# A change to a kernel

A Trainium2 kernel in Tile. Each change is traced through the code before it is run; then its result is given, and at the end why.

## The inputs

From the reference program:

~~~python
kernel_name = 'mk_recurrent_d1_jaxref_r2_1e5ea2'
~~~

The reference program's inputs, by name, type and shape:

~~~text
L0_attn_x: float32 [16, 1024, 512]
L0_attn_W_el: float32 [512, 24]
L0_attn_b_el: float32 [24]
L0_attn_W_le: float32 [24, 512]
L0_attn_b_le: float32 [512]
L0_ffn_router_w: float32 [8, 512]
L0_ffn_expert_weights: float32 [8, 512, 512]
~~~

## The kernel

This version passes the check below. Parts that the changes do not touch are left out, as marked.

~~~python
import math
from contextlib import ExitStack
import concourse.bass as bass
import concourse.tile as tile
from concourse import mybir
from concourse._compat import with_exitstack
F32 = mybir.dt.float32
BF16 = mybir.dt.bfloat16
U32 = mybir.dt.uint32
U16 = mybir.dt.uint16
I32 = mybir.dt.int32
AF = mybir.ActivationFunctionType
ALU = mybir.AluOpType
AX = mybir.AxisListType
ET = mybir.EngineType
P = 128
PSUM = bass.MemoryType.PSUM
DRAM = bass.MemoryType.DRAM
NPAIR = 28
W0, W1, BIAS, MEAN, SCALE, TOKEN, BITS, META = range(8)
ENTRY = META
# ... lines 22 to 26 left out
def kernel_body(
# ... lines 28 to 38 left out
    out: bass.AP,
):
    nc = tc.nc
    E = x.shape[-1]
    H = E // 2
    NE = expert_w.shape[0]
    L = w_lat.shape[2] - NE
    KC = E // P
    TPT = 4
    BLK = TPT * P
    xf = x.rearrange("b s e -> (b s) e")
    of = out.rearrange("b s e -> (b s) e")
    N = xf.shape[0]
    NT = N // P
    NB = N // BLK
# ... lines 54 to 62 stand in the diff
    SOON = 80
    PARTS_OF = (30, NPURE - 30)
    assert PARTS_OF[0] <= SOON - NREST
    const = ctx.enter_context(tc.tile_pool(name="const", bufs=1))
    bt = ctx.enter_context(tc.tile_pool(name="bt", bufs=1))
    dram = ctx.enter_context(tc.tile_pool(name="dram", bufs=1, space=DRAM))
    lists = dram.tile([NPAIR * N, ENTRY], I32, name="lists")
    yd = dram.tile([N, E], F32, name="yd")
    ed = dram.tile([NITEM * P, E], F32, name="ed")
    ident = const.tile([P, P], F32, name="ident")
    ident_b = const.tile([P, P], BF16, name="ident_b")
    wle3 = const.tile([96, E], BF16, name="wle3")
    w_sb = const.tile([P, NE, KC, E], F32, name="w_sb")
    small = ctx.enter_context(tc.tile_pool(name="small", bufs=3))
    mid = ctx.enter_context(tc.tile_pool(name="mid", bufs=1))
    p1c = ctx.enter_context(tc.tile_pool(name="p1c", bufs=1))
    ps_g = ctx.enter_context(tc.tile_pool(name="ps_g", bufs=2, space=PSUM))
    own = ctx.enter_context(tc.tile_pool(name="own", bufs=1))
    p1 = ExitStack()
    xin = p1.enter_context(tc.tile_pool(name="xin", bufs=5))
# ... lines 83 to 91 stand in the diff
    ones_b = p1c.tile([P, P], BF16, name="ones_b")
    ones_f = p1c.tile([1, P], F32, name="ones_f")
    iota_e = p1c.tile([P, NE], F32, name="iota_e")
    cum = p1c.tile([P, NPAIR], BF16, name="cum")
    tok = p1c.tile([P, NT], I32, name="tok")
    eps = p1c.tile([P, 1], F32, name="eps")
# ... lines 98 to 108 left out
    steplo_r = row_sb[:, NPAIR : 2 * NPAIR]
    stephi_r = row_sb[:, 2 * NPAIR : 3 * NPAIR]
    bel_r = row_sb[:, 3 * NPAIR : 3 * NPAIR + L]
# ... lines 112 to 125 stand in the diff
    ht = sp.tile([TPT * L, TPT * 12], F32, name="ht")
    scales = (2, 4, 8, 16, 32)
    lx = [math.log(sc) for sc in scales]
    NS, HW = len(scales), 2 * E // P
# ... lines 130 to 138 stand in the diff
        nc.scalar.dma_start(
            out=row_sb,
            in_=rows.rearrange("(o n) -> o n", o=1).to_broadcast([P, rows.shape[0]]),
        )
        xts[2] = load_block(2)
# ... lines 144 to 156 stand in the diff
        g.memset(st.own, 0.0)
        for h in range(0, P, P // 2):
            g.memset(st.own[h : h + P // 2, h : h + P // 2], 1.0 / E)
        kf = sp.tile([P, KC + HW], F32, name="kf")
        v.tensor_copy(kf, ki)
        st.wide = sp.tile([P, NS - 1, HW], F32, name="wide")
        st.part = sp.tile([P, NS - 1, HW], F32, name="part")
        for i, sc in enumerate(scales[:-1]):
            n = float(sc * sc)
            v.tensor_scalar(st.wide[:, i, :], kf[:, KC:], n, None, ALU.is_lt)
            v.tensor_scalar(st.part[:, i, :], st.wide[:, i, :], 1.0 / n, None, ALU.mult)
        n = float(NS)
        den = n * sum(x_ * x_ for x_ in lx) - sum(lx) ** 2
        st.slope = sp.tile([P, NS], F32, name="slope")
        for i, x_ in enumerate(lx):
            v.memset(st.slope[:, i : i + 1], -(n * x_ - sum(lx)) / den)
        v.memset(eps, EPS)
        st.kf = kf[:, 0:KC]
    def arguments():
# ... lines 176 to 181 left out
        st.by1 = sp.tile([P, 2, KC], F32, name="by1")
        st.by0 = sp.tile([P, 2, KC], F32, name="by0")
        v.tensor_scalar(st.by1[:, 0, :], ka, 0.5, 1.0, ALU.mult, ALU.add)
        v.tensor_mul(st.by1[:, 1, :], ka, ka)
        v.tensor_scalar(st.by1[:, 1, :], st.by1[:, 1, :], 0.1, 1.0, ALU.mult, ALU.add)
        v.tensor_scalar(st.by0[:, 0, :], ka, -math.pi, None, ALU.add)
        v.tensor_scalar(st.by0[:, 1, :], ka, -1.0, -0.5 * math.pi, ALU.mult, ALU.add)
    def more_constants():
        v, g = nc.vector, nc.gpsimd
        g.iota(tok, pattern=[[BLK, NB], [1, TPT]], base=0, channel_multiplier=TPT)
        g.iota(ti, pattern=[[0, 1]], base=0, channel_multiplier=1)
        g.iota(qi, pattern=[[P, NITEM]], base=0, channel_multiplier=1)
        g.memset(ioff, 0)
        g.memset(ones_b, 1.0)
        g.memset(cum, 0.0)
# ... lines 197 to 202 stand in the diff
        sums = sp.tile([P, NS], F32, name="sums")
        every = head.unsqueeze(1)
        v.tensor_mul(cut, st.part, every.to_broadcast([P, NS - 1, HW]))
        v.tensor_reduce(sums[:, 0 : NS - 1], cut, AX.X, ALU.add)
        v.tensor_reduce(sums[:, NS - 1 :], head, AX.X, ALU.add)
        pm, pn = pys[0][:, 0, 0:NS], pys[1][:, 0, 0:NS]
        nc.tensor.matmul(
            pm[:, 0 : NS - 1], st.all, sums[:, 0 : NS - 1], start=True, stop=True
        )
        nc.tensor.matmul(pm[:, NS - 1 :], st.own, sums[:, NS - 1 :], start=True, stop=True)
        arguments()
        above = sp.tile([P, NS, HW], F32, name="above")
        v.tensor_tensor(
            above, every.to_broadcast([P, NS, HW]),
            pm.unsqueeze(2).to_broadcast([P, NS, HW]), ALU.is_gt,
        )
        v.tensor_mul(above[:, 0 : NS - 1, :], above[:, 0 : NS - 1, :], st.wide)
        cnt = sp.tile([P, NS], F32, name="cnt")
        v.tensor_reduce(cnt, above, AX.X, ALU.add)
# ... lines 222 to 229 stand in the diff
        v.scalar_tensor_tensor(ly, ly, 1.0, st.slope, ALU.mult, ALU.mult, accum_out=dim)
        v.tensor_scalar(dim, dim, 1.0, 2.0, ALU.max, ALU.min)
        d2 = sp.tile([P, 1], F32, name="d2")
        v.tensor_scalar(d2, dim, 0.2, None, ALU.mult)
        arg = sp.tile([P, 2, KC], F32, name="arg")
        v.tensor_scalar(arg, st.by1, d2, dim, ALU.add, ALU.mult)
        v.tensor_add(arg, arg, st.by0)
# ... lines 237 to 314 stand in the diff
            lambda: v.tensor_copy(ht_b, ht),
            lambda: v.tensor_copy(bit_i, bit_r),
            lambda: v.tensor_copy(ident_b, ident),
            lambda: v.tensor_copy(tri_b, tri),
            lambda: v.tensor_copy(base_b, base_r[0:1, :]),
            lambda: v.tensor_copy(tf, ti),
# ... lines 321 to 330 stand in the diff
        for k in (1, 2):
            ops += [
                lambda: v.tensor_sub(wh, wh, term),
                lambda: v.tensor_copy(term, wh),
                lambda k=k: kept(k),
            ]
# ... lines 337 to 344 stand in the diff
    ps_t = p1.enter_context(tc.tile_pool(name="ps_t", bufs=2, space=PSUM))
    ps_y = p1.enter_context(tc.tile_pool(name="ps_y", bufs=2, space=PSUM))
    pys = [ps_y.tile([P, 2, 512], F32, name=f"py{i}", bufs=1) for i in range(2)]
    recs = [p1c.tile([P, 2 * GT, META], F32, name=f"rec{i}") for i in range(4)]
# ... lines 349 to 353 left out
    class Group:
        pass
    groups = [Group() for _ in range(NG)]
# ... lines 357 to 471 stand in the diff
            k.bits = small.tile([P, GT, L], BF16, name="bits", bufs=2)
            nc.vector.tensor_tensor(
                k.bits, k.ex[:, :, 0:L], negb.unsqueeze(1).to_broadcast([P, GT, L]), ALU.is_gt
            )
        def turn_bits(h):
            if h == 0:
                k.bt = small.tile([TPT * L, GT // TPT, P], BF16, name="bt", bufs=2)
            pg = ps_g.tile([P, 512], F32, name="pg")[0 : TPT * L, 0:P]
            nc.tensor.matmul(
                pg, k.bits[:, h : h + TPT, :].rearrange("p j l -> p (j l)"), ident_b, start=True, stop=True
            )
            nc.scalar.copy(k.bt[:, h // TPT, :], pg)
        def syndrome():
            pg = ps_g.tile([P, 512], F32, name="pg")[:, 0 : GT * 12]
            k.pg = pg.rearrange("p (j n) -> p j n", n=12)
# ... lines 487 to 518 left out
    def route(n: int):
        t0, S = rounds[n]
        SN = [P, S, NE]
        st = Group()
        def new(name, shape, dt=F32):
            full = [P, {S: 2 * GT}.get(shape[1], shape[1])] + list(shape[2:])
            made = small.tile(full, dt, name=name, bufs=4 if name == "dst" else 1)
            return made[:, 0 : shape[1]]
        def wide(a):
# ... lines 528 to 530 left out
        def begin():
            s, j = t0 // GT, t0 % GT
            st.ex = groups[s].wide[:, j : j + S]
            st.rec = recs[(t0 // (2 * GT)) % 4][:, t0 % (2 * GT) : t0 % (2 * GT) + S, :]
            st.mx = st.m1 = new("mx", [P, S])
            v.tensor_reduce(st.mx, st.ex[:, :, L:X], AX.X, ALU.max)
            v.tensor_copy(st.rec.bitcast(I32)[:, :, TOKEN], tok[:, t0 : t0 + S])
# ... lines 538 to 541 left out
        def total():
            st.sm = new("sm", [P, S])
            st.den = new("den", [P, S])
            st.ch = small.tile([P, 2, S], F32, name="ch", bufs=1)
            st.wt = small.tile([P, 2, S], F32, name="wt2", bufs=1)
            v.tensor_reduce(st.sm, st.pb, AX.X, ALU.add)
# ... lines 548 to 597 left out
        A = S // 4
        def quads():
            st.q4 = small.tile([P, 4, NPAIR], BF16, name="q4", bufs=1)[:, 0:A]
            o4 = st.oh.rearrange("p (a b) k -> p a b k", b=4)
            two = small.tile([P, 4, 2, NPAIR], BF16, name="q2", bufs=1)[:, 0:A]
# ... lines 603 to 605 left out
            pr = ps_g.tile([P, 512], F32, name="pg")[:, 0 : S * NPAIR]
# ... lines 607 to 638 left out
        def where():
            st.dst = new("dst", [P, S], I32)
            with nc.allow_low_precision("whole numbers"):
                v.tensor_reduce(st.dst, st.pl, AX.X, ALU.add)
# ... lines 643 to 661 left out
        def swap():
            st.lo = new("lo", [P, S])
            v.tensor_tensor(st.lo, st.athot1, st.athot2, ALU.is_gt)
            v.tensor_sub(st.den, st.wt[:, 0, :], st.wt[:, 1, :])
        weights = [
            weigh,
            biases,
            lambda: v.tensor_add(st.rec[:, :, BIAS], st.ch[:, 0, :], st.ch[:, 1, :]),
            swap,
            lambda: v.tensor_mul(st.lo, st.lo, st.den),
            lambda: v.tensor_add(st.rec[:, :, W0], st.wt[:, 1, :], st.lo),
            lambda: v.tensor_sub(st.rec[:, :, W1], st.wt[:, 0, :], st.lo),
        ]
        ranks = [None, place, where]
        ranks += [lambda: scatters.extend(lambda j=j: scatter(j) for j in range(S))]
# ... lines 677 to 686 stand in the diff
    stats = [bt.tile([P, TOKEN, n], F32, name=f"stats{i}") for i, n in enumerate(PARTS_OF)]
    woff = [bt.tile([1, 2 * P], I32, name=f"woff{i}") for i in range(2)]
    qc = bt.tile([P, NITEM], F32, name="qc")
# ... lines 690 to 695 left out
    def floors(to, src, shift):
        nc.vector.tensor_scalar(to, src, shift, 1.0 / P, ALU.add, ALU.mult)
        nc.vector.tensor_scalar(to, to, MAGIC, -MAGIC, ALU.add, ALU.add)
    def whole_ops(part: int):
        k = Group()
        n = PARTS_OF[part]
# ... lines 702 to 705 left out
            k.pc = ps_g.tile([P, 512], F32, name="pg")[0:NPAIR, 0:P]
# ... lines 707 to 713 left out
            k.po = ps_g.tile([P, 512], F32, name="pg")[:, 0 : 2 * NPAIR]
# ... lines 715 to 718 left out
        def where():
            start = mid.tile([P, 2 * NPAIR], F32, name="starts")
            nc.vector.tensor_copy(start, k.po)
            scr = mid.tile([P, NPAIR], F32, name="scr")
            k.at = mid.tile([P, 3], F32, name="at3")
            for i, st_ in enumerate((start[:, NPAIR:], steplo_r, stephi_r)):
                nc.vector.scalar_tensor_tensor(
                    scr, start[:, 0:NPAIR], tf, st_, ALU.is_le, ALU.mult,
                    accum_out=k.at[:, i : i + 1],
                )
            k.idx = mid.tile([P, 1], I32, name="idx")
            nc.vector.tensor_add(k.idx, k.at[:, 0:1], tf)
        def experts():
            k.pi = ps_g.tile([P, 512], F32, name="pg")[0:1, 0 : 2 * P]
# ... lines 733 to 750 left out
        def apart():
            k.tf = mid.tile([P, ENTRY, P], F32, name="ttf")
            nc.vector.tensor_copy(
                k.tf[0:n, 0:TOKEN, :],
                k.tt.bitcast(F32)[0:n, :, 0:TOKEN].rearrange("t c o -> t o c"),
            )
            nc.vector.tensor_copy(
                k.tf[0:n, TOKEN:, :], k.tt[0:n, :, TOKEN:].rearrange("t c o -> t o c")
            )
        def turned():
            k.pt = ps_g.tile([P, 512], F32, name="pg")[:, 0 : ENTRY * n].rearrange(
                "p (o t) -> p o t", o=ENTRY
            )
            for o in range(ENTRY):
                nc.tensor.transpose(k.pt[:, o, :], k.tf[0:n, o, :], ident[0:n, 0:n])
        def kept():
# ... lines 767 to 775 stand in the diff
            nc.tensor.matmul(k.ph, upto_o, md.full, start=True, stop=True)
        def bounded():
            if part == 0:
                md.h = mid.tile([NPAIR, P], F32, name="h")
                nc.vector.tensor_scalar(md.h, k.ph, float(n), None, ALU.min)
            else:
                more = mid.tile([NPAIR, P], F32, name="more")
                nc.vector.tensor_sub(more, k.ph, md.h)
                nc.vector.scalar_tensor_tensor(
                    md.h, more, float(n), md.h, ALU.min, ALU.add
                )
        aside.extend([None, lengths, None, full, None, rows_, None, where, upto, None, bounded])
        aside.extend([experts, None, fetch, None, None, apart, None, turned, None, kept])
    ready = set()
    def rest_b():
        pl = md.pl = ps_g.tile([P, 512], F32, name="pg")[0:NE, 0:P]
# ... lines 792 to 797 left out
        pr = md.pr = ps_g.tile([P, 512], F32, name="pg")[:, 0:NR]
# ... lines 799 to 810 left out
    def item_ends(room):
        starts = first_i.rearrange("p (e k) -> p e k", e=NE)[:, :, 0]
        end = mid.tile([P, NE], F32, name="end")
# ... lines 814 to 851 left out
    def rest_adr(i: int, room, first, past):
# ... lines 853 to 856 left out
        nc.vector.tensor_tensor(
            cmp,
            q.unsqueeze(2).to_broadcast([P, n, NPAIR]),
            first_r.unsqueeze(1).to_broadcast([P, n, NPAIR]),
# ... lines 861 to 863 left out
        nc.vector.tensor_mul(cmp, cmp, step.unsqueeze(1).to_broadcast([P, n, NPAIR]))
        nc.vector.tensor_reduce(jump, cmp, AX.X, ALU.add)
        nc.vector.tensor_add(adr_r[:, i, first:past], jump, q)
        ready.add(("rest", i, first > 0))
    routes, now, aside, thrown = [], [], [], [0]
    lead = Group()
    def lead_x():
        assert ("whole", 0) in ready
# ... lines 872 to 878 stand in the diff
    def lead_turn():
        pt = ps_t.tile([P, KC, P], F32, name="pt")
        for c in range(KC):
            nc.tensor.transpose(pt[:, c, :], lead.xn[:, c * P : (c + 1) * P], ident)
        lead.xt = own.tile([P, KC, P], F32, name="xt0")
        nc.scalar.copy(lead.xt, pt)
    def gather(dst, src, idx, limit):
        nc.gpsimd.indirect_dma_start(
            out=dst,
            out_offset=None,
            in_=src,
            in_offset=bass.IndirectOffsetOnAxis(ap=idx, axis=0),
# ... lines 891 to 893 left out
    def push(queue, n=99):
        for _ in range(n):
# ... lines 896 to 899 left out
            queue.pop(0)
        if queue and queue[0] is None:
            queue.pop(0)
    def throw(n):
        for _ in range(min(n, len(scatters))):
            scatters.pop(0)()
            thrown[0] += 1
    def pass_1():
        scales = []
        def steps(ops, n):
            for _ in range(min(n, len(ops))):
                ops.pop(0)()
        nc.scalar.preload_act_table_set("natural_log_exp_and_others")
        loads()
        constants()
# ... lines 915 to 956 stand in the diff
            push(aside)
            if g == NT - 12:
# ... lines 959 to 966 stand in the diff
    AHEAD_K, AHEAD_X, AHEAD_P, AHEAD_Y, AHEAD_N, AHEAD_T = 11, 8, 4, 5, 6, 3
    BEHIND = 3
    xgp = ctx.enter_context(tc.tile_pool(name="xgp", bufs=14))
    w1 = ctx.enter_context(tc.tile_pool(name="w1", bufs=4))
    w2 = ctx.enter_context(tc.tile_pool(name="w2", bufs=3))
    ps_x = ctx.enter_context(tc.tile_pool(name="ps_x", bufs=1, space=PSUM))
    ps_e = ctx.enter_context(tc.tile_pool(name="ps_e", bufs=4, space=PSUM))
    ps_c = ctx.enter_context(tc.tile_pool(name="ps_c", bufs=1, space=PSUM))
    room = w2.tile([P, 512], F32, name="part0", bufs=2)
    pcs = ps_c.tile([96, 4, P], F32, name="pc")
    class Tile:
        def __init__(self, kind: str, n: int):
            self.kind, self.n = kind, n
    def fetch_tok(k):
        if k.kind == "whole":
            part = int(k.n >= PARTS_OF[0])
            assert ("whole", part) in ready
            t = k.n - part * PARTS_OF[0]
            k.tok = toks[part][:, t : t + 1]
            k.bits = masks[part][:, t : t + 1]
            k.w0, k.w1, k.bias, k.mean, k.scale = (
                stats[part][:, i, t : t + 1] for i in range(TOKEN)
            )
            return
        if k.kind == "item":
            entry = w2.tile([P, ENTRY], I32, name="entry", bufs=16)
            assert ("item", k.n // GI * GI) in ready
            adr = adr_i[:, k.n : k.n + 1]
        else:
            assert ("rest", 0, k.n >= half) in ready
            entry = w2.tile([P, ENTRY], I32, name="rentry", bufs=NREST)
# ... lines 998 to 1004 stand in the diff
        if k is tiles[0]:
            k.x = lead.x
            return
        k.x = xgp.tile([P, E], F32, name="xg")
        gather(k.x, xf, k.tok, N)
    def fetch_y(k):
        if k.kind == "item":
            return
        k.row = w2.tile([P, E], F32, name="yg", bufs=8)
        gather(k.row, yd, k.tok, N)
    def fetch_parts(k):
        if k.kind == "rest":
            k.parts = []
            for h in range(2):
                assert "stored" in ready and ("rest", 1 + h, k.n >= half) in ready
                part = w2.tile([P, E], F32, name=f"part{h}", bufs=2)
                gather(part, ed, adr_r[:, 1 + h, k.n : k.n + 1], NITEM * P)
                k.parts.append(part)
    def normalize(k):
# ... lines 1024 to 1032 stand in the diff
            k.xt = lead.xt
        if k.kind == "rest" or k is tiles[0]:
            return
        pt = ps_x.tile([P, KC * P], F32, name="pt2")
        for c in range(KC):
            nc.tensor.transpose(pt[:, c * P : (c + 1) * P], k.xn[:, c * P : (c + 1) * P], ident)
        k.xt = w1.tile([P, KC, P], F32, name="xt2", bufs=4)
        nc.scalar.copy(k.xt.rearrange("p c t -> p (c t)"), pt)
    def halves(k):
        k.pl = w1.tile([P, 2 * E], U16, name="pl", bufs=2)
        nc.scalar.copy(
            k.pl.rearrange("p (h e) -> p h e", h=2),
            k.xn.bitcast(U16).rearrange("p (e h) -> p h e", h=2),
        )
        k.plt = w1.tile([P, 2 * KC, P], U16, name="plt", bufs=3)
        nc.sync.dma_start_transpose(out=k.plt, in_=k.pl)
    def joined(k):
        k.xt = w1.tile([P, KC, P], F32, name="xt2", bufs=4)
# ... lines 1051 to 1055 left out
    def load_regs(src, i: int):
# ... lines 1057 to 1063 left out
        for n in range(4):
            regs[id(src), i + n] = vals[n]
    def expert(k, h: int):
        if k.kind == "whole":
            part = int(k.n >= PARTS_OF[0])
            src, i = woff[part], h * P + k.n - part * PARTS_OF[0]
        else:
            assert "experts" in ready
            src, i = ioff, k.n
        if (id(src), i) not in regs:
            load_regs(src, i)
        return regs.pop((id(src), i))
# ... lines 1076 to 1089 stand in the diff
            return
        k.b3 = w2.tile([P, 3, 32], BF16, name="b3", bufs=3)
        some = w2.tile([P, 32], I32, name="some", bufs=2)
        nc.vector.tensor_tensor(some, k.bits.to_broadcast([P, 32]), bit_i, ALU.bitwise_and)
        nc.vector.tensor_tensor(
            k.b3,
            some.unsqueeze(1).to_broadcast([P, 3, 32]),
            bit_i.unsqueeze(1).to_broadcast([P, 3, 32]),
            ALU.is_equal,
        )
    def turn_code(k):
        if k.kind == "item":
# ... lines 1102 to 1106 left out
        k.ct = w2.tile([96, P], BF16, name="ct", bufs=4)
        nc.scalar.copy(k.ct, pc)
    def mend(k):
        if k.kind == "item":
            return
        pool, name = (ps_e, "pe") if routes or aside else (ps_g, "pg")
        pw = k.pw = pool.tile([P, E], F32, name=name)
        nc.tensor.matmul(pw, k.ct, wle3, start=True, stop=True)
# ... lines 1115 to 1128 stand in the diff
        return (slice(0, H), slice(H, E)) if k is tiles[-1] else (slice(0, E),)
    def added(k, src):
        for c in parts_of(k):
            nc.vector.scalar_tensor_tensor(
                k.acc[:, c], src[:, c], k.w1, k.acc[:, c], ALU.mult, ALU.add
            )
            nc.scalar.activation(k.acc[:, c], k.acc[:, c], AF.Silu, bias=k.bias)
    def work_on(k, beside):
        if k.kind == "item":
            pe = product(k, 0)
            beside()
            res = w2.tile([P, E], F32, name=f"part{k.n % 2}", bufs=2)
# ... lines 1141 to 1186 left out
    for kind in kinds:
# ... lines 1188 to 1231 left out
    with tc.manual_schedule():
        gone = 0
        for n in range(-AHEAD_K, NTILE + 2):
# ... lines 1235 to 1261 left out
            if n >= 0:
                throw(3)
                if now:
                    now.pop(0)()
# ... lines 1266 to 1275 left out
):
    import numpy as np
    import concourse.bacc as bacc
    from concourse.bass_utils import run_bass_kernel_spmd
# ... lines 1280 to 1289 stand in the diff
    ).split()
    golay_t = np.zeros((24, 12), np.float32)
    golay_t[:12] = [[float(v) for v in r] for r in words]
    golay_t[12:] = np.eye(12)
    golay_4 = np.zeros((96, 48), np.float32)
    for j in range(4):
# ... lines 1296 to 1302 stand in the diff
    pairs = pairs_of(NE)
    dims = 2 * NPAIR + NE + 1
    unit = np.eye(dims)
    n_, h_, c_, one = unit[:NPAIR], unit[NPAIR : 2 * NPAIR], unit[2 * NPAIR : -1], unit[-1]
    whole = [h_[k] - (h_[k - 1] if k else 0.0) for k in range(NPAIR)]
    left = [n_[k] - P * whole[k] for k in range(NPAIR)]
    row_at = [k * float(N) * one + P * whole[k] for k in range(NPAIR)]
    first = [sum(left[:k], 0.0 * one) for k in range(NPAIR)]
# ... lines 1311 to 1313 left out
    starts = [
        P * sum(c_[:e], 0.0 * one) + sum([left[k] for k in segs[e][:i]], 0.0 * one)
# ... lines 1316 to 1345 left out
    base = np.arange(NPAIR) * float(N)
# ... lines 1347 to 1369 left out
        nc.dram_tensor(n, a.shape, mybir.dt.from_np(a.dtype), kind="ExternalInput").ap()
# ... lines 1371 to 1377 left out
~~~

## The check

Each version is built for the chip and then run in the instruction-level simulator with its race detector on. The run must end, and the outputs must be finite and agree with the reference within bounds. A version can fail by a data race, a semaphore race, a deadlock, NaN or inf, wrong values, a read of memory that it has not written, or a refusal by the build. The simulator fills memory that was never written with NaN and refuses most reads of bytes that still belong to an earlier tile. Tile gives a tile its slot at its first write; tiles of one tag take their slots in the order in which the code first writes them, while other ready work may be reordered; a deadlock over slots is found when the kernel is built.

## Change 1, to the kernel above

~~~diff
--- before.py
+++ after.py
@@ -54,9 +54,8 @@
     EPS = 1e-5
     X = L + NE
     Q = E // 4
-    XQ = X + Q
-    WY = 2 * XQ
-    C = X
+    XM = X + 1
+    PW = Q + XM
     NREST = NPAIR - 1
     NPURE = NT - NREST
     NITEM = 2 * NREST + NE - 1
@@ -83,9 +82,7 @@
     front = p1.enter_context(tc.tile_pool(name="front", bufs=2))
     work = p1.enter_context(tc.tile_pool(name="work", bufs=2))
     sp = p1.enter_context(tc.tile_pool(name="sp", bufs=1))
-    cs = sp.tile([P, X + Q], F32, name="cs")
-    cd = sp.tile([P, X + Q], F32, name="cd")
-    cm = sp.tile([P, 2, H + X], F32, name="cm")
+    fw = sp.tile([P, KC, PW], F32, name="fw")
     negb = p1c.tile([P, L], F32, name="negb")
     tri = p1c.tile([P, P], F32, name="tri")
     tri_b = p1c.tile([P, P], BF16, name="tri_b")
@@ -112,14 +109,15 @@
     bit_r = row_sb[:, 3 * NPAIR + L : 3 * NPAIR + L + 32]
     bit_i = p1c.tile([P, 32], I32, name="bit_i")
     ht_b = p1c.tile([TPT * L, TPT * 12], BF16, name="ht_b")
-    def load_block(b: int):
+    def load_block(b: int, parts: int = 1):
         xt = xin.tile([P, TPT, E], F32, name="xt")
-        nc.sync.dma_start(
-            out=xt, in_=xf[b * BLK : (b + 1) * BLK, :].rearrange("(p j) e -> p j e", p=P)
-        )
+        src = xf[b * BLK : (b + 1) * BLK, :].rearrange("(p j) e -> p j e", p=P)
+        n = TPT // parts
+        for j in range(0, TPT, n):
+            nc.sync.dma_start(out=xt[:, j : j + n, :], in_=src[:, j : j + n, :])
         return xt
-    bas = w_sb[:, NE - 2, 0:2, :].rearrange("p a (b n) -> p (a b) n", b=2)
-    gbas = w_sb[:, NE - 2, 2:4, :].rearrange("p a (b n) -> p (a b) n", b=2)
+    bas = w_sb[:, NE - 2, 0, :].rearrange("p (i n) -> p i n", i=KC)
+    gbas = w_sb[:, NE - 2, 1, :].rearrange("p (i n) -> p i n", i=KC)
     wl = w_sb[0:96, NE - 3, 2, :]
     wh = w_sb[0:96, NE - 3, 3, :]
     lat = sp.tile([P, KC, X], F32, name="lat")
@@ -130,9 +128,9 @@
     head = sp.tile([P, HW], F32, name="head")
     def loads():
         nc.sync.dma_start(out=head, in_=xf[0:2, :].rearrange("t (a j) -> (t a) j", j=HW))
-        nc.sync.dma_start(out=bas, in_=basis.rearrange("(c p) n -> p c n", p=P))
+        nc.sync.dma_start(out=bas, in_=basis)
         for b in range(2):
-            xts[b] = load_block(b)
+            xts[b] = load_block(b, 2 - b)
         nc.scalar.dma_start(out=lat, in_=w_lat)
         nc.scalar.dma_start(out=ident, in_=square[:, 0, :])
         nc.scalar.dma_start(out=ht, in_=golay_t)
@@ -144,13 +142,14 @@
         nc.sync.dma_start(out=tri, in_=square[:, 1, :])
         nc.sync.dma_start(out=wl, in_=w_le3)
         nc.sync.dma_start(out=ord_sb, in_=orders)
-        xts[3] = load_block(3)
+        for b in range(3, 5):
+            xts[b] = load_block(b)
     def constants():
         v, g = nc.vector, nc.gpsimd
         ki = sp.tile([P, KC + HW], I32, name="ki")
         g.iota(ki[:, KC:], pattern=[[1, HW]], base=0, channel_multiplier=HW)
-        g.iota(ki[:, 0:2], pattern=[[2, 2]], base=0, channel_multiplier=4)
-        g.iota(ki[:, 2:4], pattern=[[2 * P, 2]], base=1, channel_multiplier=2)
+        g.iota(ki[:, 0:3], pattern=[[1, 3]], base=0, channel_multiplier=2)
+        g.iota(ki[:, 3:4], pattern=[[0, 1]], base=1, channel_multiplier=2)
         st.all = sp.tile([P, P], F32, name="all")
         st.own = sp.tile([P, P], F32, name="own")
         g.memset(st.all, 1.0)
@@ -197,6 +196,11 @@
         g.memset(ones_f, 1.0)
         for e in range(NE):
             g.memset(iota_e[:, e : e + 1], float(e))
+        g.memset(fw[:, 0, PW - 1 :], 1.0 / E)
+        g.memset(fw[:, 1:KC, PW - 1 :], 0.0)
+    def mirrored(to, src, sub: bool):
+        op = nc.vector.tensor_sub if sub else nc.vector.tensor_add
+        op(to, src[..., 0, :], src[..., 1, ::-1])
     def setup():
         v = nc.vector
         cut = sp.tile([P, NS - 1, HW], F32, name="cut")
@@ -222,8 +226,6 @@
         nc.tensor.matmul(pn, st.all, cnt, start=True, stop=True)
         ly = sp.tile([P, NS], F32, name="ly")
         v.tensor_scalar(ly, pn, 1.0, None, ALU.max)
-        for py in pys:
-            v.memset(py[:, 1, X + H : WY], 0.0)
         nc.scalar.activation(ly, ly, AF.Ln)
         nc.scalar.preload_act_table(AF.Sin)
         dim = sp.tile([P, 1], F32, name="dim")
@@ -237,78 +239,46 @@
         sn = sp.tile([P, 2, KC], F32, name="sn")
         nc.scalar.activation(sn, arg, AF.Sin)
         nc.scalar.preload_act_table_set("natural_log_exp_and_others")
-        wp = sp.tile([P, 2, X], F32, name="wp")
+        two = sp.tile([P, 2, 2, X], F32, name="two")
         wt = sp.tile([P, KC, X], F32, name="wt")
-        v.tensor_add(wp, lat[:, 0:2, :], lat[:, 2:4, :])
-        v.tensor_sub(wt[:, 2:4, :], lat[:, 0:2, :], lat[:, 2:4, :])
-        total(0)
+        v.tensor_add(two[:, 0], lat[:, 0:2, :], lat[:, 2:4, :])
+        v.tensor_sub(two[:, 1], lat[:, 0:2, :], lat[:, 2:4, :])
+        v.tensor_add(wt[:, 0:2, :], two[:, :, 0, :], two[:, :, 1, :])
+        v.tensor_sub(wt[:, 2:4, :], two[:, :, 0, :], two[:, :, 1, :])
+        for i in range(2):
+            fold(0, i, slice(0, 2))
         gain = sp.tile([P, KC], F32, name="gain")
         v.tensor_mul(gain, sn[:, 0, :], sn[:, 1, :])
-        for c in range(KC):
-            n_ = Q if c < 2 else H
-            v.tensor_scalar(
-                gbas[:, c, 0:n_], bas[:, c, 0:n_], gain[:, c : c + 1], None, ALU.mult
-            )
-        for h in range(2):
-            nc.tensor.matmul(
-                pys[0][:, h, 0:Q], bas[:, h, 0:Q], gbas[:, h, 0:Q], start=True, stop=True
-            )
-        for i in range(2):
-            for c in range(2):
-                nc.tensor.matmul(
-                    pys[1][:, i, 0:H], bas[:, 2 + c, i * P : (i + 1) * P], gbas[:, 2 + c, :],
-                    start=(c == 0), stop=(c == 1),
-                )
-        for g in range(1, 4):
-            total(g)
-        v.tensor_add(wt[:, 0, :], wp[:, 0, :], wp[:, 1, :])
-        v.tensor_sub(wt[:, 1, :], wp[:, 0, :], wp[:, 1, :])
-        spread(0)
-        level()
-        fold(0)
-        spread(1)
-        nc.scalar.copy(cs[:, X:], pys[0][:, 0, 0:Q])
-        nc.scalar.copy(cd[:, X:], pys[0][:, 1, 0:Q])
-        v.tensor_scalar(cs[:, L:X], wt[:, 0, L:], 0.25, None, ALU.mult)
-        v.tensor_scalar(cd[:, L:X], wt[:, 1, L:], 0.25, None, ALU.mult)
-        v.tensor_scalar(cm[:, :, H + L :], wt[:, 2:4, L:], 0.5, None, ALU.mult)
-        spread(2)
-        nc.scalar.copy(cm[:, :, 0:H], pys[1][:, :, 0:H])
+        v.tensor_mul(gbas, bas, gain.unsqueeze(2).to_broadcast([P, KC, Q]))
+        pf = pys[0][:, 1, :].rearrange("p (i n) -> p i n", i=KC)
+        for i in range(KC):
+            nc.tensor.matmul(pf[:, i, :], bas[:, i, :], gbas[:, i, :], start=True, stop=True)
+        pw = ps_g.tile([P, 512], F32, name="pg")
+        middle = pw[:, KC * L : KC * L + NE]
+        pw = pw[:, 0 : KC * L].rearrange("p (c n) -> p c n", n=L)
+        nc.tensor.matmul(middle, st.all, wt[:, 0, L:], start=True, stop=True)
+        for i in range(2, 4):
+            fold(0, i, slice(0, 2))
+        nc.scalar.copy(fw[:, 0:2, 0:Q], pf[:, 0:2, :])
+        v.tensor_copy(fw[:, 2:4, 0:Q], pf[:, 2:4, :])
         transpose(0)
-        pw = ps_g.tile([P, 512], F32, name="pg")[:, 0 : KC * L].rearrange(
-            "p (c n) -> p c n", n=L
-        )
-        nc.tensor.matmul(pw[:, 0, :], cs[:, X:], wt[:, 0, 0:L], start=True, stop=True)
-        nc.tensor.matmul(pw[:, 1, :], cd[:, X:], wt[:, 1, 0:L], start=True, stop=True)
-        for i in range(2):
-            for c in range(2):
-                nc.tensor.matmul(
-                    pw[:, 2 + i, :], cm[:, c, i * P : (i + 1) * P], wt[:, 2 + c, 0:L],
-                    start=(c == 0), stop=(c == 1),
-                )
-        spread(3)
-        fold(1)
-        begin, middle, end = scale(0, slice(0, TPT))
-        begin()
-        nc.scalar.copy(cs[:, 0:L], pw[:, 0, :])
-        nc.scalar.copy(cd[:, 0:L], pw[:, 1, :])
-        nc.scalar.copy(cm[:, :, H : H + L], pw[:, 2:4, :])
-        middle()
-        transpose(1)
-        end()
-        total(4)
-        spread(4)
-        total(5)
-        spread(5)
+        v.scalar_tensor_tensor(wt[:, 0, L:], middle, -1.0 / P, wt[:, 0, L:], ALU.mult, ALU.add)
+        for i in range(KC):
+            nc.tensor.matmul(pw[:, i, :], fw[:, i, 0:Q], wt[:, i, 0:L], start=True, stop=True)
+        v.tensor_scalar(fw[:, :, Q + L : Q + X], wt[:, :, L:], 0.25, None, ALU.mult)
+        v.tensor_copy(fw[:, :, Q : Q + L], pw)
+        for i in range(4):
+            fold(0, i, slice(2, 4))
+    def apart(a, *n):
+        if len(n) == 1:
+            return a.rearrange("p (a n) -> p a n", a=n[0])
+        return a.rearrange("p (a h n) -> p a h n", a=n[0], h=n[1])
     def setup_code():
         v = nc.vector
         term = sp.tile([96, E], BF16, name="term")
         def kept(k):
             r = slice(32 * k, 32 * k + 32)
-            v.tensor_copy(
-                by_turns(wle3[r, 0:H]), term[r, 0:H].rearrange("p (a q c) -> p a q c", a=2, c=C)
-            )
-            v.tensor_copy(wle3[r, H:E], term[r, H:E])
+            v.tensor_copy(wle3[r, :], term[r, :])
         ops = [
             lambda: v.tensor_scalar(rev, iota_e, -1.0, float(NE), ALU.mult, ALU.add),
             lambda: v.tensor_scalar(negb, bel_r, -1.0, None, ALU.mult),
@@ -321,10 +291,9 @@
             lambda: v.tensor_copy(qf, qi),
             lambda: v.tensor_add(wh[:, 0:H], wl[:, 0:H], wl[:, H:E]),
             lambda: v.tensor_sub(wh[:, H:E], wl[:, 0:H], wl[:, H:E]),
-            lambda: v.tensor_scalar(wh, wh, 0.5, None, ALU.mult),
-            lambda: v.tensor_add(wl[:, 0:Q], wh[:, 0:Q], wh[:, Q:H]),
-            lambda: v.tensor_sub(wl[:, Q:H], wh[:, 0:Q], wh[:, Q:H]),
-            lambda: v.tensor_scalar(wh[:, 0:H], wl[:, 0:H], 0.5, None, ALU.mult),
+            lambda: mirrored(apart(wl[:, 0:H], 2), apart(wh, 2, 2), False),
+            lambda: mirrored(apart(wl[:, H:E], 2), apart(wh, 2, 2), True),
+            lambda: v.tensor_scalar(wh, wl, 0.25, None, ALU.mult),
             lambda: v.tensor_copy(term, wh),
             lambda: kept(0),
         ]
@@ -337,8 +306,7 @@
         return ops
     GT = 2 * TPT
     NG = NT // GT
-    AHEAD_S, AHEAD_L = 11, 17
-    PBUFS = AHEAD_S + 1
+    AHEAD_S, AHEAD_L = 6, 21
     RT = 2 * GT
     rounds = [(t, RT) for t in range(0, NT, RT)]
     xts = {}
@@ -357,115 +325,119 @@
     for s in range(NG):
         groups[s].rec = recs[(s // 2) % 4][:, (s % 2) * GT : (s % 2 + 1) * GT, :]
     st = Group()
-    ps, pms, pmts, ybs = {}, {}, {}, {}
-    def total(g: int):
+    ts, hs, pmts, ybs = {}, {}, {}, {}
+    folds = []
+    def fold(b: int, i: int, js=slice(0, TPT)):
+        k, a = groups[b * TPT // GT], b * TPT % GT
+        x = xts[b][:, js, :]
+        if b not in ts:
+            ts[b] = front.tile([P, TPT, E], F32, name="halved", bufs=1)
+            hs[b] = front.tile([P, TPT, E], F32, name="folded", bufs=2)
+        t, h = ts[b][:, js, :], hs[b][:, js, :]
+        if i == 0:
+            if a == 0 and js.start == 0:
+                k.first = small.tile([P, GT], F32, name="first", bufs=4)
+                k.sq2 = small.tile([P, GT], F32, name="sq2", bufs=4)
+            nc.vector.tensor_add(t[:, :, 0:H], x[:, :, 0:H], x[:, :, H:E])
+            nc.vector.tensor_copy(k.first[:, a + js.start : a + js.stop], x[:, :, 0])
+        elif i == 1:
+            nc.vector.tensor_sub(t[:, :, H:E], x[:, :, 0:H], x[:, :, H:E])
+        else:
+            to = h[:, :, 0:H] if i == 2 else h[:, :, H:E]
+            mirrored(
+                to.rearrange("p j (a n) -> p j a n", a=2),
+                t.rearrange("p j (a h n) -> p j a h n", a=2, h=2),
+                i == 3,
+            )
+    def spread(g: int):
+        k, j = groups[g // GT], g % GT
+        x = xts[g // TPT][:, g % TPT, :]
+        if j == GT - 1:
+            k.bn = small.tile([P, 6], F32, name="bn", bufs=2)
+            nc.vector.bn_stats(k.bn, x)
+            return
+        no = work.tile([P, E], BF16, name="no", bufs=1)
+        nc.scalar.activation(
+            no, x, AF.Square, bias=x[:, 0:1], scale=-1.0, accum_out=k.sq2[:, j : j + 1],
+        )
+    def blocks(py):
+        return py[:, :, 0 : 2 * PW].rearrange("p h (a c) -> p h a c", a=2)
+    def take(g: int):
         k, j = groups[g // GT], g % GT
         if j == 0:
-            k.sum = small.tile([P, GT], F32, name="sum")
-            k.sq2 = small.tile([P, GT], F32, name="sq2")
-        xr = xts[g // TPT][:, g % TPT, :]
-        ps[g] = front.tile([P, H], F32, name="pp", bufs=PBUFS)
-        nc.vector.scalar_tensor_tensor(
-            ps[g], xr[:, 0:H], 1.0, xr[:, H:E], ALU.mult, ALU.add,
-            accum_out=k.sum[:, j : j + 1],
-        )
-        if g % TPT == TPT - 1:
-            a = j - TPT + 1
-            means.append((k, slice(a, j + 1)))
-    means = []
-    def level():
-        while means:
-            k, js = means.pop()
-            nc.scalar.activation(k.rec[:, js, MEAN], k.sum[:, js], AF.Copy, scale=-4.0 / E)
-    def spread(g: int):
-        k, j = groups[g // GT], g % GT
-        no = work.tile([P, E], BF16, name="no", bufs=2)
-        nc.scalar.activation(
-            no, xts[g // TPT][:, g % TPT, :], AF.Square, bias=k.sum[:, j : j + 1],
-            scale=-float(E), accum_out=k.sq2[:, j : j + 1],
-        )
-    def scale(s: int, js=slice(0, 8)):
+            k.raw = small.tile([P, GT, XM], F32, name="raw", bufs=2)
+        py = pys[g % 2]
+        nc.vector.tensor_reduce(
+            k.raw[:, j, :], blocks(py)[:, :, :, Q:PW].rearrange("p h a c -> p c h a"),
+            AX.XY, ALU.add,
+        )
+    def scale(s: int):
         k = groups[s]
-        r = k.rec[:, js, SCALE]
-        per = 1.0 / E**3
+        r, mean = k.rec[:, :, SCALE], k.raw[:, :, X]
         o = Group()
+        v = nc.vector
         def made(name):
-            return small.tile([P, GT], F32, name=name, bufs=2)[:, js]
+            return small.tile([P, GT], F32, name=name, bufs=2)
+        def off():
+            o.d, o.dev = made("ln_d"), made("dev")
+            v.tensor_copy(k.rec[:, :, MEAN], mean)
+            v.tensor_sub(o.d, mean, k.first)
+            v.tensor_mul(o.d, o.d, o.d)
+            v.scalar_tensor_tensor(
+                o.dev[:, 0 : GT - 1], o.d[:, 0 : GT - 1], -float(E), k.sq2[:, 0 : GT - 1],
+                ALU.mult, ALU.add,
+            )
+            o.ag = small.tile([P, 2], F32, name="ag", bufs=2)
+            v.bn_aggr(o.ag, k.bn)
+            v.tensor_scalar(o.dev[:, GT - 1 :], o.ag[:, 1:2], float(E), None, ALU.mult)
+            v.tensor_scalar(o.dev, o.dev, 1.0 / E, 0.0, ALU.mult, ALU.max)
         def a():
             o.ln = made("ln")
-            nc.scalar.activation(o.ln, k.sq2[:, js], AF.Ln, bias=eps, scale=per)
+            nc.scalar.activation(o.ln, o.dev, AF.Ln, bias=eps)
             o.v = made("ln_v")
-            nc.vector.tensor_scalar(o.v, k.sq2[:, js], -0.5 * per, -0.5 * EPS, ALU.mult, ALU.add)
+            v.tensor_scalar(o.v, o.dev, -0.5, -0.5 * EPS, ALU.mult, ALU.add)
         def b():
             nc.scalar.activation(o.ln, o.ln, AF.Exp, scale=-0.5)
             o.sq = made("ln_sq")
             nc.scalar.activation(o.sq, o.ln, AF.Square)
         def c():
-            nc.vector.tensor_mul(o.v, o.sq, o.v)
-            nc.vector.scalar_tensor_tensor(r, o.v, 1.5, o.ln, ALU.add, ALU.mult)
-        return [a, b, c]
-    def fold(g: int):
-        k, j = groups[g // GT], g % GT
-        xr = xts[g // TPT][:, g % TPT, :]
-        p = ps.pop(g)
-        sd = front.tile([P, H], F32, name="sd")
-        nc.vector.scalar_tensor_tensor(
-            sd[:, 0:Q], p[:, 0:Q], k.rec[:, j, MEAN : MEAN + 1], p[:, Q:H], ALU.add, ALU.add
-        )
-        nc.vector.tensor_sub(sd[:, Q:H], p[:, 0:Q], p[:, Q:H])
-        m = front.tile([P, H], F32, name="mm")
-        nc.vector.tensor_sub(m, xr[:, 0:H], xr[:, H:E])
-        pms[g] = sd, m
+            v.tensor_mul(o.v, o.sq, o.v)
+            v.scalar_tensor_tensor(r, o.v, 1.5, o.ln, ALU.add, ALU.mult)
+            if s % 2 == 0:
+                k.wide = small.tile([P, 2 * GT, X], F32, name="ex", bufs=2)
+                k.ex = k.wide[:, 0:GT]
+            else:
+                k.ex = groups[s - 1].wide[:, GT:]
+            v.tensor_mul(k.ex, k.raw[:, :, 0:X], r.unsqueeze(2).to_broadcast([P, GT, X]))
+        return [off, a, b, c]
     def transpose(g: int):
-        pm = pms.pop(g)
+        h = hs[g // TPT][:, g % TPT, :]
         pt = ps_t.tile([P, KC, P], F32, name="pt")
         for c in range(KC):
-            nc.tensor.transpose(pt[:, c, :], pm[c // 2][:, c % 2 * P : (c % 2 + 1) * P], ident)
+            nc.tensor.transpose(pt[:, c, :], h[:, c * P : (c + 1) * P], ident)
         pmts[g] = front.tile([P, KC, P], F32, name="pmt", bufs=2)
         nc.scalar.copy(pmts[g], pt)
-    def by_turns(a):
-        return a.rearrange("p (q a c) -> p a q c", a=2, c=C)
-    def y_room(g: int):
-        b = g // TPT
-        if g % TPT == 0:
-            ybs[b] = work.tile([P, TPT, 2, WY], F32, name="yb", bufs=2)
-        return ybs[b][:, g % TPT, :]
     def filt(g: int):
-        k, j = groups[g // GT], g % GT
+        b, j = g // TPT, g % TPT
         pmt = pmts.pop(g)
         py = pys[g % 2]
-        both = by_turns(py[:, 0, 0:WY])
-        for a, w in enumerate((cs, cd)):
+        for i in range(KC):
             nc.tensor.matmul(
-                both[:, a], pmt[:, a, :], w.rearrange("p (q c) -> p q c", c=C),
-                start=(a == 0), stop=(a == 1),
-            )
-        for c in range(2):
-            nc.tensor.matmul(
-                py[:, 1, 0 : X + H], pmt[:, 2 + c, :], cm[:, c, :], start=(c == 0), stop=(c == 1)
-            )
-        nc.scalar.activation(
-            y_room(g), py[:, :, 0:WY], AF.Copy, scale=k.rec[:, j, SCALE : SCALE + 1]
-        )
-        if g % TPT == TPT - 1:
-            store(g // TPT)
+                blocks(py)[:, i // 2, i % 2, :], pmt[:, i, :], fw[:, i, :],
+                start=True, stop=True,
+            )
+        if j == 0:
+            ybs[b] = work.tile([P, TPT, E], F32, name="yb", bufs=2)
+        nc.scalar.copy(
+            ybs[b][:, j, :].rearrange("p (h a n) -> p h a n", h=2, a=2),
+            blocks(py)[:, :, :, 0:Q],
+        )
+        if j == TPT - 1:
+            store(b)
     def store(b: int):
         nc.sync.dma_start(
-            out=yd[b * BLK : (b + 1) * BLK, :].rearrange("(p j) n -> p j n", p=P),
-            in_=ybs[b].rearrange("p j h n -> p j (h n)")[:, :, 2 * X : 2 * X + E],
-        )
-    def take_ex(b: int, first: int = 0, past: int = TPT):
-        s, a = b * TPT // GT, b * TPT % GT
-        k = groups[s]
-        if s % 2:
-            k.ex = groups[s - 1].wide[:, GT:]
-        elif a + first == 0:
-            k.wide = small.tile([P, 2 * GT, X], F32, name="ex", bufs=2)
-            k.ex = k.wide[:, 0:GT]
-        to = k.ex[:, a + first : a + past]
-        y = ybs[b][:, first:past]
-        nc.vector.tensor_add(to, y[:, :, 0, 0:X], y[:, :, 0, X : 2 * X])
-        nc.vector.tensor_add(to, to, y[:, :, 1, H : H + X])
+            out=yd[b * BLK : (b + 1) * BLK, :].rearrange("(p j) n -> p j n", p=P), in_=ybs[b]
+        )
     def code(s: int):
         k = groups[s]
         def bits():
@@ -677,10 +649,8 @@
         ranks += [more, lambda: v.tensor_add(cum, cum, st.mo)]
         ops += [quads, None, rank] + chances + weights
         return ops + ranks
-    def load_expert(e: int):
-        nc.sync.dma_start(
-            out=w_sb[:, e, :, :], in_=expert_w[e].rearrange("(c p) o -> p c o", p=P)
-        )
+    def load_expert(e: int, c: int):
+        nc.sync.dma_start(out=w_sb[:, e, c, :], in_=expert_w[e][c * P : (c + 1) * P, :])
     qf = bt.tile([P, NITEM], F32, name="qf")
     toks = [bt.tile([P, n], I32, name=f"toks{i}") for i, n in enumerate(PARTS_OF)]
     masks = [bt.tile([P, n], I32, name=f"masks{i}") for i, n in enumerate(PARTS_OF)]
@@ -767,9 +737,6 @@
             nc.vector.tensor_copy(toks[part], k.pt[:, TOKEN, :])
             nc.vector.tensor_copy(masks[part], k.pt[:, BITS, :])
             nc.vector.tensor_copy(stats[part], k.pt[:, 0:TOKEN, :])
-            nc.vector.tensor_scalar(
-                stats[part][:, MEAN, :], stats[part][:, MEAN, :], -0.25, None, ALU.mult
-            )
             ready.add(("whole", part))
         def upto():
             k.ph = ps_g.tile([P, 512], F32, name="pg")[0:NPAIR, 0:P]
@@ -872,7 +839,8 @@
         lead.x = own.tile([P, E], F32, name="x0")
         gather(lead.x, xf, toks[0][:, 0:1], N)
     def lead_normal():
-        lead.xn = work.tile([P, E], F32, name="xn0", bufs=1)
+        assert not folds
+        lead.xn = front.tile([P, TPT, E], F32, name="halved", bufs=1)[:, 0, :]
         nc.vector.tensor_scalar(
             lead.xn, lead.x, stats[0][:, MEAN, 0:1], stats[0][:, SCALE, 0:1], ALU.subtract, ALU.mult
         )
@@ -915,42 +883,39 @@
         more_constants()
         setup()
         rest = setup_code()
-        totals, spreads = list(range(6, NT)), list(range(6, NT))
-        for g in range(-2, NT):
-            if (g + AHEAD_L) % TPT == 0 and 4 <= (g + AHEAD_L) // TPT < NB:
+        spreads = list(range(NT))
+        folds.extend((b, i) for b in range(1, NB) for i in range(4))
+        loaded = 0
+        for g in range(-1, NT):
+            if (g + AHEAD_L) % TPT == 0 and 5 <= (g + AHEAD_L) // TPT < NB:
                 xts[(g + AHEAD_L) // TPT] = load_block((g + AHEAD_L) // TPT)
-            if g >= 4 and g % TPT == 2 and g // TPT <= NE:
-                load_expert(g // TPT - 1)
-            if g % TPT == 1 and g > 1:
-                take_ex(g // TPT - 1)
+            if loaded < NE * KC and loaded * (NT - 12) <= (g - 5) * NE * KC:
+                load_expert(*divmod(loaded, KC))
+                loaded += 1
             if g < 0:
                 continue
-            if g + 2 < NT:
-                fold(g + 2)
-            level()
+            if g > 0:
+                take(g - 1)
+                if g % GT == 0:
+                    scales += scale(g // GT - 1) + [lambda s=g // GT - 1: now.extend(code(s))]
+            while folds and 4 * folds[0][0] + folds[0][1] <= min(2 * g + 5, g + 6):
+                fold(*folds.pop(0))
             steps(scales, 1)
-            while totals and totals[0] <= g + AHEAD_S + 1 and totals[0] <= 2 * g + GT:
-                total(totals.pop(0))
-            while spreads and spreads[0] <= g + AHEAD_S and spreads[0] <= 2 * g + GT - 1:
-                spread(spreads[0])
-                s, j = divmod(spreads.pop(0), GT)
-                if j == GT - 1:
-                    scales += scale(s, slice(TPT, GT)) if s == 0 else scale(s)
-            if 1 < g + 1 < NT:
+            while spreads and spreads[0] <= min(g + AHEAD_S, 2 * g + 1):
+                spread(spreads.pop(0))
+            if g + 1 < NT:
                 transpose(g + 1)
             steps(rest, 2)
             if g == NT - 1:
                 lead_turn()
             filt(g)
-            if g % GT == 1 and g > 1:
-                now.extend(code(g // GT - 1))
             for n, (t, size) in enumerate(rounds):
-                if g == t + size + 1:
+                if g == t + size + 6:
                     routes.extend(route(n))
                     if t + size == SOON:
                         routes.append(lambda: whole_ops(0))
             if g < NT - TPT:
-                throw(1)
+                throw(1 + (g > SOON))
             if now:
                 now.pop(0)()
             push(routes, 4)
@@ -959,8 +924,10 @@
                 lead_x()
             if g == NT - 4:
                 lead_normal()
-        assert not scales
-        take_ex(NB - 1)
+        assert loaded == NE * KC
+        take(NT - 1)
+        for op in scales + scale(NG - 1):
+            op()
     with tc.manual_schedule():
         pass_1()
     p1.close()
@@ -998,7 +965,7 @@
             adr = adr_r[:, 0, k.n : k.n + 1]
         gather(entry, lists, adr, NPAIR * N)
         k.tok, k.bits = (entry[:, i : i + 1] for i in (TOKEN, BITS))
-        k.w0, k.w1, k.bias, k.low, k.scale = (
+        k.w0, k.w1, k.bias, k.mean, k.scale = (
             entry.bitcast(F32)[:, i : i + 1] for i in range(TOKEN)
         )
     def fetch_x(k):
@@ -1024,9 +991,6 @@
         if k.kind == "rest" or k is tiles[0]:
             return
         k.xn = w1.tile([P, E], F32, name="xn2", bufs=4)
-        if k.kind == "item":
-            k.mean = w2.tile([P, 1], F32, name="mean1", bufs=2)
-            nc.vector.tensor_scalar(k.mean, k.low, -0.25, None, ALU.mult)
         nc.vector.tensor_scalar(k.xn, k.x, k.mean, k.scale, ALU.subtract, ALU.mult)
     def turn(k):
         if k is tiles[0]:
@@ -1076,14 +1040,15 @@
     def product(k, h: int):
         pe = ps_e.tile([P, E], F32, name="pe")
         e = expert(k, h)
-        for c in range(KC):
-            nc.tensor.matmul(
-                pe.unsqueeze(1),
-                k.xt[:, c, :],
-                w_sb[:, bass.ds(e, 1), c, :],
-                start=(c == 0),
-                stop=(c == KC - 1),
-            )
+        for o in parts_of(k) if h else (slice(0, E),):
+            for c in range(KC):
+                nc.tensor.matmul(
+                    pe[:, o].unsqueeze(1),
+                    k.xt[:, c, :],
+                    w_sb[:, bass.ds(e, 1), c, o],
+                    start=(c == 0),
+                    stop=(c == KC - 1),
+                )
         return pe
     def triple(k):
         if k.kind == "item":
@@ -1115,14 +1080,14 @@
     def spread_out(k):
         if k.kind == "item":
             return
-        nc.vector.tensor_add(k.row, k.pw, k.row)
-        k.mix = w2.tile([P, E], F32, name="mix", bufs=3)
-        sd, m = by_turns(k.row[:, 0:H]), k.row[:, H:E]
-        mix = k.mix[:, 0:H].rearrange("p (a q c) -> p a q c", a=2, c=C)
-        nc.vector.tensor_add(mix[:, 0], sd[:, 0], sd[:, 1])
-        nc.vector.tensor_sub(mix[:, 1], sd[:, 0], sd[:, 1])
-        nc.vector.tensor_sub(k.mix[:, H:E], k.mix[:, 0:H], m)
-        nc.vector.tensor_add(k.mix[:, 0:H], k.mix[:, 0:H], m)
+        nc.vector.scalar_tensor_tensor(k.row, k.row, k.scale, k.pw, ALU.mult, ALU.add)
+        mix = w2.tile([P, E], F32, name="mix", bufs=1)
+        to, pos, neg = apart(mix, 2, 2), apart(k.row[:, 0:H], 2), apart(k.row[:, H:E], 2)
+        nc.vector.tensor_add(to[:, :, 0, :], pos, neg)
+        nc.vector.tensor_sub(to[:, :, 1, ::-1], pos, neg)
+        k.mix = k.row
+        nc.vector.tensor_add(k.mix[:, 0:H], mix[:, 0:H], mix[:, H:E])
+        nc.vector.tensor_sub(k.mix[:, H:E], mix[:, 0:H], mix[:, H:E])
     def scaled(out, src, k):
         nc.scalar.activation(out, src, AF.Copy, scale=k.w0)
     def parts_of(k):
@@ -1280,10 +1245,16 @@
     E = L0_attn_x.shape[-1]
     N = L0_attn_x.shape[0] * L0_attn_x.shape[1]
     NE = L0_ffn_expert_weights.shape[0]
-    k = np.arange(E)
-    turn = 2.0 * np.pi * ((k[:, None] * k[None, :]) % E) / E
-    basis = ((np.cos(turn) + np.sin(turn)) / np.sqrt(E)).astype(np.float32)
-    basis = np.concatenate([basis[k::n, : E // 2] for k, n in ((0, 4), (2, 4), (1, 2))])
+    p, n = np.arange(P), np.arange(P) + 0.5
+    tables = ((np.cos, 2 * p), (np.sin, 2 * p + 1), (np.sin, 2 * p + 2), (np.cos, 2 * p + 1))
+    basis = np.stack(
+        [
+            np.sqrt(np.where(k == 0, 0.0, np.where(k == E // 2, 1.0, 2.0)) / E)[:, None]
+            * f(2.0 * np.pi * k[:, None] * n[None, :] / E)
+            for f, k in tables
+        ],
+        axis=1,
+    ).astype(np.float32)
     words = (
         "111011100011 110111000110 101110001101 011100011011 000011111111 111100000000 "
         "000011110000 110011001100 101010101010 010101010101 100110011001 011001100110"
@@ -1296,7 +1267,8 @@
         golay_4[24 * j : 24 * j + 24, 12 * j : 12 * j + 12] = golay_t
     square = np.stack([np.eye(P), np.triu(np.ones((P, P)), 1)], axis=1).astype(np.float32)
     w_lat = np.concatenate([np.asarray(L0_attn_W_el), np.asarray(L0_ffn_router_w).T], axis=1)
-    w_lat = w_lat.reshape(E // P, P, -1).transpose(1, 0, 2)
+    w_lat = w_lat.reshape(E // P, P, -1).transpose(1, 0, 2).copy()
+    w_lat[:, 1::2] = w_lat[::-1, 1::2].copy()
     w_le3 = np.zeros((3, 32, E), np.float32)
     w_le3[:, :24] = np.asarray(L0_attn_W_le)
     w_le3[:, 24] = np.asarray(L0_attn_b_le)
~~~

### Trace

1. Hunks, in order.
- Constants: `XM = X + 1`, `PW = Q + XM`; XQ, WY and C go.
- `fw` [P,KC,PW] replaces cs, cd and cm.
- `load_block` may split its DMA. `bas`/`gbas` become [P,4,128] views of `w_sb[:, NE-2, 0:2]`.
- Block 4 moves into `loads`; `ki` gets new frequencies.
- `more_constants` fills the last column of `fw`; `mirrored` is new.
- `setup` rebuilds filter and weights; `setup_code` folds W_le; AHEAD_S is 6, AHEAD_L 21.
- Totals and levels give way to `fold` (tags halved bufs=1, folded bufs=2), `spread`, `take`, `scale`, `filt`.
- Expert loads go by chunk; the -0.25 steps are removed; `lead.xn` takes tag halved.
- The pass_1 schedule changes; `product` may run by halves; `spread_out` scales and unfolds.
- Host: new basis, reversed odd chunks of `w_lat`.

2. Sizes. NPAIR=28 gives NE=8. `ht` is TPT*L rows with a 96-row Golay table, so L=24 and X=32. E=512 fits `pys` halves of 512 and Q=128=P. PW=161, so `blocks` spans 322 fp32 columns, 1288 bytes of a 2048-byte bank. `pw` plus `middle` needs 4*24+8=104 columns. The PSUM pools are unchanged.

3. SBUF change in pass 1. front: halved 8192 + folded 16384 replaces pp 12288 + sd 2048 + mm 2048, or +8192. work: yb falls from 20480 to 16384, `no` loses 1024, xn0 loses 2048. sp loses about 750 net. small gains about 2112 for `raw` and a few hundred more. Growth is near 2.5 KiB. The total cannot be formed, since many tiles are hidden.

4. Does the folded algebra hold? Even frequencies come from x[n]+x[n+256], odd ones from the difference. With the half-sample shift, n to 255-n leaves cos even and sin odd for even k, and reverses that for odd k. `h` order is (sum,sym), (diff,sym), (sum,anti), (diff,anti). Tables are cos 2p, sin 2p+1, sin 2p+2, cos 2p+1: a match. `ki[:,0:3]` is 2p, 2p+1, 2p+2 and `ki[:,3]` is 2p+1: a match.

5. `np.where(k == 0, 0.0, ...)` removes DC instead of giving it norm 1. Is this wrong? The input is now raw x, not mean-subtracted, and normalized rows have zero mean, so dropping DC performs the subtraction. It closes. k=256 appears once, with norm 1/E, correct for sin(pi(n+.5)).

6. Weights. `w_lat[:, 1::2] = w_lat[::-1, 1::2].copy()` supplies the mirror; `two` then `wt` yields the same four combinations in the same order. The dot product of raw x with W is a quarter of the sum of folded products, hence 0.25. The mean of W must leave only `wt[:,0]`: four times the mean is the sum over p divided by 128, as `-1.0 / P` with `st.all` of ones gives. Latent columns take F times `wt` with no factor, right because the filter yields unfolded components.

7. `fw` writers: 0:Q by two copies, Q:Q+L from `pw`, Q+L:Q+X from `wt`, column 160 by memsets in `more_constants`, called before `setup`. `filt` reads all 161 after them. All 322 columns that `take` and the ACT copy read are written by four matmuls, so removing the py memset leaves nothing unwritten.

8. PSUM flags. Two start=True matmuls share each py bank, and `middle` shares with `pw`. The Trainium skill's PSUM page says that first_mm clears bits over the bank but not data; every such group is complete before the next starts, so values stay. ACT copies and DVE reduces the same py banks; both are tracked accesses to one tile, with waits generated. `product` by halves completes one K loop before the next start: safe too.

9. Variance. `spread` gives the sum of (x0-x)^2 and `off` subtracts E*(mean-x0)^2. Column 7 of sq2 is never written; `off` reads only `0 : GT - 1`, and the last column comes from `bn_aggr`. `first` is filled for a=0 and a=4, in setup as 0:2 and 2:4.

10. Fold order. At g=0 the bound is min(5,6)=5, at g=1 it is 7, so block 1 is folded before transpose(4) at g=3. Block b finishes at g=4b-3, its first transpose is at g=4b-1. At the end NT-1 <= g+6 from g=NT-7, so `assert not folds` at NT-4 holds. halved: fold(b+1,0) follows fold(b,3) in code. folded: fold(2,2) at g=4 reuses block 0, last transposed at g=2.

11. xin slots. At g=-1 block 5 takes block 0's slot, whose readers spread(0..3) come later in code, at g=0 and 1. Can this deadlock? The DMA waits on SP. Those ACT reads need x, `sq2`, `no`, and ACT's earlier copies of transposes and filt(0), which need nothing queued on SP after block 5: the first store is at g=3, the first expert chunk at g=5. At g=3 block 6 waits for tokens 6 and 7, spread in that same trip (bound 7); store(0) comes after it on SP, and nothing before those spreads needs it. At g=7 tokens 8..11 are already spread (bound 12). No cycle.

12. Expert chunks: the scratch views are chunk 22 onwards; `rest`, some 25 ops at two a trip, ends near g=13. With NT=128 chunk 22 comes near g=85, chunk 31 near g=118: `assert loaded == NE * KC` holds.

13. scale(s) enters at g=8(s+1); its steps run off, a, b, c, then code at +4. Route starts at t+22, after `wide` of the second group is made at t+19. SOON's route starts five trips later, 86, while the throw doubles beyond 80. The `("whole", 0)` assert for `lead_x` depends on hidden op counts; roughly 11 trips of route and 11 of aside end near 107, against NT-12=116. The margin is about nine trips. The last group's code is appended in pass_1; whether hidden lines append it too is not shown.

14. `spread_out`: row*scale+pw, with pw folded by 0.25; `mix[:, :, 1, ::-1]` is the inverse mirror; then sum and difference into `k.row`, whose old halves were consumed into `mix`. `k.row` lives longer in yg with 8 slots, five ahead: a delay, not a cycle. `apart` in `whole_ops` is a local name and does not shadow here. Mean consumers all read the true mean.

15. Operands: the reversed step of -1 is an ordinary element step, which the Trainium skill's VectorE page counts among its unit steps; the free dims number at most three.

16. Weighing: no fault is established. The riskiest new access is the block 5 load into block 0's slot, closed by `spreads[0] <= min(g + AHEAD_S, 2 * g + 1)` needing no later SP work. Remaining doubt lies in hidden timing asserts and SBUF space. A pass is forecast.

Verdict before the run: it passes the check (chance of passing: 72 in 100).

### Result

The version passed the check. It also gave the right result on a Trainium2 chip.

## Why change 1 passed

A near version read memory that it had not written, or went out of bounds:

~~~text
RuntimeError: Attempt to read data for sbuf tensor sq2_263 (id: 80) accessed memory that's partially uninitialized
~~~

From that version to this one:

~~~diff
--- before.py
+++ after.py
@@ -384,5 +384,8 @@
             v.tensor_sub(o.d, mean, k.first)
             v.tensor_mul(o.d, o.d, o.d)
-            v.scalar_tensor_tensor(o.dev, o.d, -float(E), k.sq2, ALU.mult, ALU.add)
+            v.scalar_tensor_tensor(
+                o.dev[:, 0 : GT - 1], o.d[:, 0 : GT - 1], -float(E), k.sq2[:, 0 : GT - 1],
+                ALU.mult, ALU.add,
+            )
             o.ag = small.tile([P, 2], F32, name="ag", bufs=2)
             v.bn_aggr(o.ag, k.bn)
~~~

The weak place is `sq2`, a tile of `GT` = 8 columns of which `spread` fills seven. For `j == GT - 1` it runs `nc.vector.bn_stats(k.bn, x)` and returns, so the `Square` activation with `accum_out=k.sq2[:, j : j + 1]` never writes column 7. In this version `off` reads `k.sq2[:, 0 : GT - 1]` into `o.dev[:, 0 : GT - 1]`. `o.dev[:, GT - 1 :]` comes from `bn_aggr` as `o.ag[:, 1:2]` times `float(E)`, so all eight columns of `o.dev` are written before `o.dev` is scaled and given to `Ln`.

The near version passed whole `k.sq2` and `o.d` to `scalar_tensor_tensor`. Its message names `sq2_263` and says "partially uninitialized": seven columns written, eight read. `o.dev[:, GT - 1 :]` is overwritten later anyway, so the unwritten value would not have reached the scale. The deciding rule is the check's: memory never written may not be read by an instruction such as this `scalar_tensor_tensor`. It comes from the check's text and the message. No run shows what the near version does on a chip.

`first` is complete: `setup` folds block 0 in slices 0:2 and 2:4, and `fold` copies every later slice. The printed lines also keep the new fold and load order sound, and this version passed both the check and the chip.

The trace in hindsight. The forecast was right. Step 9 decided it: it names the unwritten column 7 of `sq2` and the slice that avoids it.

Step 12, "some 25 ops at two a trip, ends near g=13": the printed list has 16 ops plus 6 from the loop, 22, ending at g=10. Step 13, "The last group's code is appended in pass_1": printed `pass_1` appends code only up to group NG-2, since the last g divisible by `GT` is NT-8; afterwards only `scale(NG - 1)` runs. Step 13, "`wide` of the second group is made at t+19": it is made for the first group, at t+11; t+19 fills its second half.

Step 13's trip counts rested on unprinted lines. The pass settles the doubts over space and the timing asserts.

To carry over. When one column of a statistics tile is moved to another engine and instruction, check that every reader of the old tile is narrowed to the columns still written, even where the extra result is overwritten later.
